# A change to a kernel

A Trainium2 kernel in raw Bass. Each change is traced through the code before it is run; then its result is given, and at the end why.

## The inputs

From the reference program:

~~~python
kernel_name = 'mk_flamingo_gated_d2_seqx_r4_b286a4'
~~~

The reference program's inputs, by name, type and shape:

~~~text
x: float32 [4, 1024, 256]
ctx_1024: float32 [4, 77, 256]
mask_BxS_ff1: float32 [4, 1024]
mask_BxS2_ik0: int32 [4, 77]
g_xattn: float32 [2]
g_ffn: float32 [2]
L0_xattn_Ws: float32 [256, 256]
L0_xattn_W: float32 [256, 256]
L0_xattn_w: float32 [256, 1]
L0_xattn_b: float32 [1, 256]
L0_xattn_Wcw: float32 [1, 256]
L0_xattn_bcw: float32 [1]
L0_xattn_Wcb: float32 [1, 256]
L0_xattn_bcb: float32 [1]
L0_ffn_W: float32 [256, 256]
L0_ffn_b: float32 [256]
L0_ffn_lora_down: float32 [4, 100]
L0_ffn_lora_up: float32 [50, 4]
L0_ffn_down_aux: float32 [100, 256]
L0_ffn_up_aux: float32 [256, 50]
L1_xattn_Wq: float32 [256, 256]
L1_xattn_bq: float32 [256]
L1_xattn_Wk: float32 [256, 256]
L1_xattn_bk: float32 [256]
L1_xattn_Wv: float32 [256, 256]
L1_xattn_bv: float32 [256]
L1_xattn_Wo: float32 [256, 256]
L1_xattn_bo: float32 [256]
L1_ffn_router_w: float32 [16, 256]
L1_ffn_bias: float32 [16]
L1_ffn_gate_w: float32 [16, 256, 256]
L1_ffn_up_w: float32 [16, 256, 256]
L1_ffn_down_w: float32 [16, 256, 256]
L1_ffn_sh_gate_w: float32 [256, 512]
L1_ffn_sh_up_w: float32 [256, 512]
L1_ffn_sh_down_w: float32 [512, 256]
~~~

## The kernel

This version passes the check below. Parts that the changes do not touch are left out, as marked.

~~~python
from contextlib import ExitStack
from dataclasses import dataclass
import numpy as np
import concourse.bass as bass
from concourse import mybir
F32 = mybir.dt.float32
F16 = mybir.dt.float16
I32 = mybir.dt.int32
ALU = mybir.AluOpType
ACT = mybir.ActivationFunctionType
AX = mybir.AxisListType.X
P = 128
D = 256
KC = D // P
B, S, TXT = 4, 1024, 77
TOK = 512
NT = TOK // P
STEPS = B * S // TOK
# ... lines 19 to 27 left out
E, NG, EPG, TOPG, TOPK = 16, 4, 4, 2, 4
EX = E + 2
# ... lines 30 to 32 left out
HRING = 3
SETS = 2 * GRP
SLOTS = 3 * EX
# ... lines 36 to 43 left out
PRELUDE0 = [42, 43, 45, 47, 53]
PHASES = [NORM1, NORM1 + 1, NORM1T, FEAT, COPY]
BUSY = (10, 12, 18, 20, 31, 32, 33, 36, 37, 42, 48)
BUSY1 = (2, 12, 22, 24, 26, 28, 29, 31, 32, 33, 37)
TANH_SLOTS, TANH_SLOTS1 = ([i for i in range(1, SLOTS - 2) if i not in busy][:SETS] for busy in (BUSY, BUSY1))
KV0 = 20
KV_AT = {0: 0, 1: 1, 2: 2, 7: 3}
AHEAD = [b for s, b in KV_AT.items() if b and s < 2 * b + 1]
class Tile:
    def __init__(self, t):
        self.t, self.half = t, t % HALVES
    def at(self, per, k):
        return self.t * per + k
    def batch_at(self, per, k):
        return self.t // HALVES * per + k
    def batch(self):
        return self.t // HALVES
GROUPS = STEPS // 2
CHUNKS = 2 * NT
BLOCKS = 48
NPAIR = BLOCKS // 2
ROWS_G = BLOCKS * P
WORDS = NPAIR
PLACE = 4
XS = 47
SCATTER = 6
# ... lines 70 to 76 stand in the diff
D_LN2T, D_LIN, D_LN3T, D_Q, D_QLO, D_PEAK, D_SC, D_PV, D_OT, D_WO, D_LN4T = 0, 1, 0, 1, 1, 0, 0, 0, 1, 1, 0
P_SC = 1
D_SOFT, A_EXP, D_EXP, A_FILM, D_FILM = 0, 0, 0, 0, 0
D_COPY = 0
ADD_LAG = 9
ROWS_RING = 6
PIECES = 12
COMB_AT = [(6 * SLOTS, 5), (8 * SLOTS, 5), (10 * SLOTS, 5)]
@dataclass
class Unit:
    n: int
    at: int
    routed: bool
    tile: int = 0
    e: int = 0
    f: int = 0
    g: int = 0
    pair: int = 0
    r: int = 0
    entries: tuple = ()
    y_ps: tuple = ()
    y_used: tuple = ()
    bank: int = 0
    stored: int = 0
    late: bool = False
    kept: int = 0
def plan():
    units = []
    nxt = [0] * GROUPS
    def routed(s, u, g):
        p = nxt[g]
        nxt[g] += 1
# ... lines 109 to 124 stand in the diff
    freed = []
    for n, v in enumerate(units):
        v.n = n
        if v.routed:
            v.entries = (entries, entries + 1)
        elif v.f:
            v.entries = (entries,)
        entries += len(v.entries)
        v.bank = len(freed)
        v.late = v.routed and v.at >= LATE
        if v.routed or v.f:
            v.y_ps = (y_ps + 1, y_ps + 2)
            y_ps += 2
        if v.late:
            y_kept += 1
            v.kept = y_kept
            freed.append((True, y_kept))
        elif v.routed:
            y_used += 1
            v.y_used = (y_used,)
            freed.append((False, y_used))
        elif v.f:
            v.y_used = (y_used + 1, y_used + 2)
            y_used += 2
            freed += [(False, y_used - 1), (False, y_used)]
        if v.routed:
            stored[4 * v.late + n % 4] += 16
            v.stored = stored[4 * v.late + n % 4]
    assert nxt == [NPAIR] * GROUPS
    return units, freed
LATE = STEPS * SLOTS
# ... lines 156 to 170 left out
def scatter_slot(n, s):
    return SCATTER + (n // 4 * 3 if s < STEPS else n // 2)
# ... lines 173 to 180 left out
def preludes(i, sc):
    if sc is None or sc.t == STEPS - 1:
# ... lines 183 to 192 left out
def build(nc, a, out):
    ctx = ExitStack()
    with ctx:
# ... lines 196 to 204 left out
        y_dram = [nc.dram_tensor(f"y_rows{n}", [ROWS_G, D], F32, kind="Internal").ap() for n in range(GROUPS)]
        x_part = nc.dram_tensor("x_part", [STEPS, P, NT * D], F32, kind="Internal").ap()
# ... lines 207 to 236 left out
        xT_hi, xT_lo = sb("xT_hi", [P, KC, TOK], F16), sb("xT_lo", [P, KC, TOK], F16)
        eT_hi, eT_lo = sb("eT_hi", [P, KC, TOK], F16), sb("eT_lo", [P, KC, TOK], F16)
# ... lines 239 to 258 left out
        before = sb("before", [P, P], F16)
        ones = sb("ones", [P, P], F16)
        iota = sb("iota", [P, BLOCKS])
        grank = sb("grank", [P, CHUNKS, E])
        gw = sb("gw", [P, CHUNKS, E])
        sel = sb("sel", [P, CHUNKS, E], F16)
        slot_i = sb("slot_i", [P, 3, CHUNKS, TOPK], I32)
        wk = sb("wk", [P, 3, CHUNKS, TOPK])
# ... lines 267 to 300 left out
        pick = xn_flat[:, 0:TOPK * P].rearrange("p (k c e) -> p k c e", k=TOPK, c=CHUNKS)
        pick_w = xn_flat[:, TOPK * P:2 * TOPK * P].rearrange("p (k c e) -> p k c e", k=TOPK, c=CHUNKS)
        p0 = 2 * PAIRS
        over = work[:, p0:p0 + E * 8].rearrange("p (e j) -> p e j", e=E)
        lows = work[:, p0 + 128:p0 + 384].rearrange("p (e f) -> p e f", e=E)
        dest = work[:, p0 + 384:p0 + 512].rearrange("p (c e) -> p c e", c=CHUNKS)
        share, nblk, first, past = (work[:, p0 + 512 + E * n:p0 + 512 + E * (n + 1)] for n in range(4))
        slot_f = work[:, p0 + 576:p0 + 608].rearrange("p (c k) -> p c k", c=CHUNKS)
        owner = work[0:1, p0 + 608:p0 + 608 + BLOCKS]
        K_ahead = xg[:, :, :, :].rearrange("p a b c -> p (a b c)")[:, 0:2 * KC * PAIRS].rearrange("p (a k n) -> p a k n", a=2, k=KC)
        V_ahead = down[:, :, :, :, :].rearrange("p a b c d -> p (a b c d)")[:, 0:2 * PCH * KC * P].rearrange(
            "p (m a k n) -> p m a k n", m=PCH, a=2, k=KC)
        kv_dram = [nc.dram_tensor(f"kv_rows{b}", [P, 2 * KC * (PAIRS + PCH * P)], F16, kind="Internal").ap() for b in AHEAD]
        k_rows = [t[:, 0:2 * KC * PAIRS].rearrange("p (a k n) -> p a k n", a=2, k=KC) for t in kv_dram]
        v_rows = [t[:, 2 * KC * PAIRS:].rearrange("p (m a k n) -> p m a k n", m=PCH, a=2, k=KC) for t in kv_dram]
        rows_ring = [tanh_tiles[:, n // 2, 2 * (n % 2):2 * (n % 2) + 2].rearrange("p a (k d) -> p (a k) d", k=2) for n in range(2 * (HRING - 1))]
        rows_ring += [xscan[:, :, :], feat[:, :, :].rearrange("p c (k d) -> p (c k) d", k=2)]
        y_late = [tanh_tiles[:, HRING - 1, n] for n in range(4)]
        def store_rows(eng, v):
            rows = y_dram[v.g][v.pair * 2 * P:(v.pair + 1) * 2 * P, :].rearrange("(b p) d -> p b d", p=P)
            eng.dma_start(rows, y_rows(v).rearrange("p (b d) -> p b d", b=2)).then_inc(y_stored[4 * v.late + v.n % 4], 16)
        def y_rows(v):
            return y_late[v.n % 4] if v.late else y_out[v.n % 4]
        stage = [tile[:, n, :] for n in range(2)]
        stage += [down[:, n].rearrange("p a b c -> p (a b c)").bitcast(F32) for n in range(4)]
        stage += [xg[:, n].rearrange("p a b -> p (a b)").bitcast(F32) for n in range(2)]
# ... lines 327 to 332 stand in the diff
        psY = ctx.enter_context(nc.psum_tensor("psY", [P, 2, 512], F32))
        RHO = 2
        consts = sem("consts")
        x_loaded = [sem("x_loaded0"), sem("x_loaded1")]
        xscan_loaded = sem("xscan_loaded")
        part_stored = [sem("part_stored0"), sem("part_stored1")]
        xc_loaded = [sem("xc_loaded0"), sem("xc_loaded1")]
        xc_stored = [sem("xc_stored0"), sem("xc_stored1")]
        gathered, added, final_stored = sem("gathered"), sem("added"), sem("final_stored")
        rows_got = [sem(f"rows_got{n}") for n in range(ROWS_RING)]
        w_stored, w_lin_loaded, w_scan_loaded = sem("w_stored"), sem("w_lin_loaded"), sem("w_scan_loaded")
        xs_hi, xs_done = sem("xs_hi"), sem("xs_done")
        sel_ready, pos_ps, pos_read = sem("sel_ready"), sem("pos_ps"), sem("pos_read")
        slots_ready, ids_ready, scattered = sem("slots_ready"), sem("ids_ready"), sem("scattered")
        zero_filled = sem("zero_filled")
        xg_loaded = [sem(f"xg_loaded{n}") for n in range(XGRING)]
        y_stored = [sem(f"y_stored{n}") for n in range(8)]
        place_chain, add_chain = sem("place_chain"), sem("add_chain")
        ctx_loaded, text_loaded, wc_loaded, lora_loaded, rows_loaded = (
            sem(n) for n in ("ctx_loaded", "text_loaded", "wc_loaded", "lora_loaded", "rows_loaded"))
        small_loaded = [sem(f"small_loaded{n}") for n in range(6)]
        stage_loaded = [sem(f"stage_loaded{n}") for n in range(RING)]
        split_done = sem("split_done")
        down_stored = [sem(f"down_stored{n}") for n in range(4)]
        setup_pe, setup_dve, setup_act, setup_chain, pool_chain = (
            sem(n) for n in ("setup_pe", "setup_dve", "setup_act", "setup_chain", "pool_chain"))
# ... lines 359 to 364 left out
        xT_ps = sem("xT_ps")
        hi_ready = sem("hi_ready")
        lo_ready = sem("lo_ready")
# ... lines 368 to 408 left out
        def run(prelude, slot):
# ... lines 410 to 412 left out
            for s in range(LAST + 1):
                for i in range(SLOTS):
                    slot(i, s, Tile(s) if s < STEPS else None, Tile(s - 1) if 0 < s <= STEPS else None)
            for i in range(FINAL):
                slot(i, LAST + 1, None, None)
        def place_due(i, s):
            g = (s - 3) // 2
            return g if i == PLACE and s % 2 and 0 <= g < GROUPS else None
        def chunk_due(i, s, lag):
            for g, (start, every) in enumerate(COMB_AT):
                late = s * SLOTS + i - start - lag(g)
                if late >= 0 and late % every == 0 and late // every < CHUNKS:
                    return g, late // every, g * CHUNKS + late // every
            return None
        def gathers_before(n):
            return TOPK * ((n - CHUNKS) // ROWS_RING)
        def buffer(n):
            return (n - CHUNKS) % ROWS_RING
# ... lines 431 to 445 left out
        def _(sp):
# ... lines 447 to 450 left out
            def load_scan(st):
                if st.t:
                    sp.wait_ge(xn_scan, st.at(1, 0))
                if st.t == STEPS - 1:
                    sp.wait_ge(added, CHUNKS)
# ... lines 456 to 508 left out
            def slot(i, s, sc, st):
                T = s * SLOTS + i
                if st and i == 2:
                    if st.t == 0:
                        sp.wait_ge(w_stored, 64)
                    sp.wait_ge(feat_ps, min(s + 1, STEPS))
# ... lines 515 to 521 left out
                if st and i == 26 and s <= STEPS - 2:
# ... lines 523 to 541 left out
                if v and v.routed:
                    if v.r == 0:
                        sp.wait_ge(kv_saved, 48 * len(AHEAD))
                    if v.pair == 0:
                        sp.wait_ge(scattered, 16 * CHUNKS * TOPK * (v.g + 1))
# ... lines 547 to 574 left out
                if sc and 1 <= sc.t < STEPS - 1 and i == (44 if sc.t == STEPS - 2 else 3):
                    load_scan(Tile(s + 1))
                if 2 <= s < STEPS and i == 38:
# ... lines 578 to 580 left out
                if 2 <= s < STEPS and i == 43:
# ... lines 582 to 590 left out
                if due:
                    g, c, n = due
                    sp.wait_ge(added, n + 1)
                    sp.dma_start(ov[2 * g + c // NT][:, c % NT], xc[:, n % 2]).then_inc(xc_stored[n % 2], 16)
            run(None, slot)
            for c in range(CHUNKS):
                sp.wait_ge(added, (GROUPS - 1) * CHUNKS + c + 1)
                sp.dma_start(ov[2 * GROUPS - 2 + c // NT][:, c % NT], x[:, c // NT, c % NT]).then_inc(final_stored, 16)
            for n in range(2):
                sp.wait_ge(xc_stored[n], 16 * ((GROUPS - 1) * CHUNKS // 2))
            sp.wait_ge(final_stored, 16 * CHUNKS)
        @block.gpsimd
        def _(pool):
# ... lines 604 to 639 left out
            def gather(n):
                g, c = n // CHUNKS, n % CHUNKS
                if n >= CHUNKS + ROWS_RING:
                    pool.wait_ge(added, n - ROWS_RING + 1)
                dst = rows_ring[buffer(n)] if g else xscan
                for k in range(TOPK):
                    pool.indirect_dma_start(dst[:, k], None, y_dram[g],
                                            bass.IndirectOffsetOnAxis(ap=slot_i[:, g % 3, c, k:k + 1], axis=0)).then_inc(
                        rows_got[buffer(n)] if g else gathered, 16)
            def keep_pace(i, s):
                if s < STEPS:
                    pool.wait_ge(rho_part, rho_by(s, i - 1))
                elif s <= LAST:
                    pool.wait_ge(up_ps, ups_by(s * SLOTS + i - 3))
            def slot(i, s, sc, st):
                T = s * SLOTS + i
                if 2 <= s < STEPS + 2 and i == 0:
# ... lines 657 to 666 left out
                if st and i == XS:
                    mine = xs[:, st.half]
                    pool.wait_ge(xn_ready, st.at(3, 3))
                    if st.t >= 2:
                        pool.wait_ge(scattered, 16 * CHUNKS * TOPK * (st.t // 2))
# ... lines 672 to 675 left out
                if s % 2 and 0 <= g < GROUPS and i >= SCATTER:
# ... lines 677 to 684 left out
                    mine = [n for n in range(CHUNKS * TOPK) if scatter_slot(n, s) == i]
                    if mine:
                        keep_pace(i, s)
                    for n in mine:
                        c, k = n // TOPK, n % TOPK
# ... lines 690 to 692 left out
                if due:
                    g, c, n = due
                    if c == 0:
# ... lines 696 to 700 left out
                        else:
                            pool.wait_ge(rho_part, STEPS * SETS)
                    if g == 0 and n:
                        pool.wait_ge(added, n)
# ... lines 705 to 720 left out
            for m, count in enumerate(group_stored(GROUPS - 1)):
                pool.wait_ge(y_stored[m], count)
            for c in range(CHUNKS):
                gather((GROUPS - 1) * CHUNKS + c)
        @block.tensor
        def _(pe):
# ... lines 727 to 761 left out
                    for k in range(KC):
                        turn(psE[:, 2, 384 + k * E:384 + (k + 1) * E], rw_rows[0:E, k, :], E)
                    pe.matmul(psF[0:4, 0, 0:D], lora_dT[0:100, :], down_aux[0:100, :], start=True, stop=True).then_inc(setup_pe, 1)
                if part == 3:
                    pe.wait_ge(setup_dve, 4)
                    pe.matmul(psF[0:50, 0, 0:D], lora_uT[0:4, 0:50], lora1[0:4, :], start=True, stop=True).then_inc(setup_pe, 1)
                if part == 4:
                    pe.wait_ge(setup_dve, 5)
                    pe.wait_ge(small_loaded[1], 16)
                    wnat = small_stage[1].rearrange("p (o d) -> p o d", o=2)
                    for k in range(KC):
                        pe.matmul(psY[:, k, 0:D], lora2[0:50, k * P:(k + 1) * P], up_auxT[0:50, :], start=True, stop=False)
                        for o in range(2):
                            last = pe.matmul(psY[:, k, o * P:(o + 1) * P], wnat[:, o, k * P:(k + 1) * P], ident[:, :],
                                             start=False, stop=o == 1)
                    last.then_inc(setup_pe, 1)
            owners = {}
            def routed_product(out_, w_hi, w_lo, e, f, v, b):
                mine = slice(b * P, (b + 1) * P)
                n = v.r % XGRING
                return product(out_, [(w_hi[:, bass.ds(e, 1), k, f * P:(f + 1) * P].rearrange("p o d -> p (o d)"),
                                       w_lo[:, bass.ds(e, 1), k, f * P:(f + 1) * P].rearrange("p o d -> p (o d)"),
                                       xg[:, n, k, mine], xg[:, n, KC + k, mine]) for k in range(KC)])
            def gate_up(v, bank, w_hi, w_lo):
                if v.routed:
                    for b in range(2):
                        for f in range(2):
# ... lines 789 to 796 stand in the diff
                word = pe.value_load(ids[0:1, v.g % 2, v.pair:v.pair + 1])
                owners[v.n] = [pe.snap((word >> (4 * b)) & 15, min_val=0, max_val=E - 1) for b in range(2)]
                for e in owners[v.n]:
                    for c in range(2 * KC):
                        pe.lower_val((e * (KC * D) + c * P) * 2)
            def gate(v):
                if v.n == 0:
                    pe.wait_ge(split_done, len(staged))
                if v.n >= 2:
                    pe.wait_ge(g_done, v.n - 1)
                if v.routed:
                    pe.wait_ge(xg_loaded[v.r % XGRING], 16 * (v.r // XGRING + 1))
                else:
                    pe.wait_ge(lo_ready, Tile(v.tile).at(8, 8))
                gate_up(v, 2 * v.n % 3, gate_hi, gate_lo).then_inc(gate_ps, 1)
            def up(v):
                if v.n >= 1:
                    pe.wait_ge(silu_done, v.n)
                gate_up(v, (2 * v.n + 1) % 3, up_hi, up_lo).then_inc(up_ps, 1)
                owners.pop(v.n, None)
            def down_part(v, b):
                if b == 0:
                    low_wait(pe, v.n)
                bank = v.bank if v.routed else v.bank + b
                if bank >= 2 and (b == 0 or not v.routed):
                    late, count = FREED[bank - 2]
                    if late:
# ... lines 824 to 840 left out
            def positions():
                chosen = sel[:, :, :].rearrange("p c e -> p (c e)")
                width = CHUNKS * E
                pe.matmul(psF[:, 1, 0:width], before[:, :], chosen, start=True, stop=False)
                for c in range(1, CHUNKS):
                    pe.matmul(psF[:, 1, c * E:width], ones[:, :], chosen[:, 0:width - c * E], start=False, stop=c == CHUNKS - 1)
                for c in range(CHUNKS):
                    last = pe.matmul(psF[:, 1, width:width + E], ones[:, :], sel[:, c], start=c == 0, stop=c == CHUNKS - 1)
# ... lines 849 to 862 left out
            def prelude(j, st):
# ... lines 864 to 872 left out
                if j == FEAT:
# ... lines 874 to 878 left out
                    for c in range(KC):
                        last = product(psF[:, c], [(W0h[:, k, c * P:(c + 1) * P], W0l[:, k, c * P:(c + 1) * P],
                                                    xT_hi[:, k], xT_lo[:, k]) for k in range(KC)])
# ... lines 882 to 893 left out
            def slot(i, s, sc, st):
                T = s * SLOTS + i
# ... lines 896 to 947 left out
                if i == SOFT:
                    pe.wait_ge(rhoT_ready, st.at(1, 1))
                    if st.t < STEPS - 1:
# ... lines 951 to 956 left out
                if i == LN2T:
# ... lines 958 to 962 left out
                    transpose_x(xT_ps)
                if i == LIN:
                    pe.wait_ge(lo_ready, st.at(8, 2))
                    if st.t:
                        pe.wait_ge(w_lin_loaded, 16 * 2 * st.t)
                    for t in range(NT):
                        last = product(psF[:, t // 2, t % 2 * D:t % 2 * D + D],
                                       [(xT_hi[:, k, t * P:(t + 1) * P], xT_lo[:, k, t * P:(t + 1) * P],
# ... lines 971 to 973 left out
                if i == LN3T:
                    pe.wait_ge(xn_ready, st.at(3, 2))
                    transpose_x(xT_ps)
                if i == QPROJ:
                    pe.wait_ge(lo_ready, st.at(8, 4))
                    pe.wait_ge(w_scan_loaded, 16 * min(2 * st.t + 1, 2 * STEPS - 2))
                    for c in range(KC):
                        product(psF[:, c], [(Wqh[:, k, c * P:(c + 1) * P], Wql[:, k, c * P:(c + 1) * P],
                                             xT_hi[:, k], xT_lo[:, k]) for k in range(KC)]).then_inc(q_ps, 1)
# ... lines 983 to 1019 left out
                    c = PV.index(i)
                    pe.wait_ge(p_lo_ready, st.at(2 * PCH, PCH * (c + 1)))
                    for t in range(NT):
                        cut, col = slice(t * P, (t + 1) * P), t % 2 * (P + HC)
                        for k in range(PCH):
                            rows = ROWS[k]
                            pe.matmul(psF[:, t // 2, col:col + P + HC], p_hi[0:rows, k, cut], V_hi[0:rows, k, c],
                                      start=k == 0, stop=False)
                            pe.matmul(psF[:, t // 2, col:col + P], p_hi[0:rows, k, cut], V_lo[0:rows, k, c],
                                      start=False, stop=False)
                            last = pe.matmul(psF[:, t // 2, col:col + P + HC], p_lo[0:rows, k, cut], V_hi[0:rows, k, c],
                                             start=False, stop=k == PCH - 1)
                    last.then_inc(pv_ps, 1)
                if i == OT:
                    pe.wait_ge(o_ready, st.at(2, 2))
                    transpose_x(xT_ps)
                if i == WO:
                    pe.wait_ge(lo_ready, st.at(8, 6))
                    pe.wait_ge(w_lin_loaded, 16 * (2 * st.t + 1))
                    for t in range(NT):
                        last = product(psF[:, t // 2, t % 2 * D:t % 2 * D + D],
                                       [(xT_hi[:, k, t * P:(t + 1) * P], xT_lo[:, k, t * P:(t + 1) * P],
                                         Woh[:, k, :], Wol[:, k, :]) for k in range(KC)])
                        if t % 2:
                            last.then_inc(wo_ps, 1)
                if i == LN4T:
                    pe.wait_ge(xn_ready, st.at(3, 3))
# ... lines 1047 to 1055 stand in the diff
        @block.scalar
        def _(act):
            def high_half(dst, ready, per, n, st, done, last=0):
                if on_dve(last, st):
                    return
                for c in range(KC):
                    act.wait_ge(ready, st.at(per, 2 * n + c + 1))
                    act.copy(dst[:, c], psF[:, c]).then_inc(done, 1)
            def prelude(j, st):
                if j == NORM1T:
                    high_half(xT_hi, xT_scan, 2, 0, st, hi_scan, last=2)
            def scan(i, st):
                for s in range(SETS):
                    if i == tanh_slots(st)[s]:
                        g, c = s // 2, s % 2
                        if s == 0:
                            act.wait_ge(feat_ready, st.at(1, 1))
                        if s == 6 and st.t == 0:
                            act.wait_ge(rows_loaded, 128)
                            act.activation(gains[:, :], gains[:, :], ACT.Tanh).then_inc(setup_act, 1)
                        js = range(min(4, TXT - 4 * g))
                        n = st.at(SETS, s)
                        if n >= HRING:
                            act.wait_ge(rho_part, n - HRING + 1)
                        for j in js:
                            col = st.batch() * TXT + 4 * g + j
                            act.activation(tanh_tiles[:, n % HRING, j], feat[:, c], ACT.Tanh,
                                           bias=text_bias[:, c, col:col + 1]).then_inc(h_ready, 1)
            def slot(i, s, sc, st):
                T = s * SLOTS + i
# ... lines 1086 to 1113 left out
                if v and v.late:
                    if v.kept == 1:
                        act.wait_ge(rho_part, STEPS * SETS)
# ... lines 1117 to 1125 left out
                if i == SOFT + 1 + A_EXP:
                    act.wait_ge(sm_sub, st.at(1, 1))
                    act.activation(sm[:, 2], sm[:, 1], ACT.Exp).then_inc(sm_exp, 1)
                if i == FILM + A_FILM:
                    act.wait_ge(film_in, st.at(1, 1))
                    for n in range(2):
                        last = act.activation(film[:, n], film[:, n], ACT.Tanh, bias=bc_row[:, n:n + 1])
                    last.then_inc(film_ready, 1)
                if i == LN2T + A_LN2T:
                    high_half(xT_hi, xT_ps, 8, 0, st, hi_ready)
                if i == LN3T + A_LN3T:
                    high_half(xT_hi, xT_ps, 8, 1, st, hi_ready)
                if i == QPROJ + A_Q and not on_dve(0, st):
                    for c in range(KC):
                        act.wait_ge(q32_ready, st.at(2, c + 1))
                        act.copy(qT_hi[:, c], xn_t[:, c]).then_inc(q_hi, 1)
                if i == PEAKT + A_PEAKT:
                    act.wait_ge(peakT_ps, st.at(1, 1))
                    act.mul(peakT[0:32, :], psF[0:32, 0], -1.0).then_inc(peakT_ready, 1)
                for m in range(2 * PCH):
                    if i == SCORE_SLOTS[m] + A_SC:
                        k, rows = m % PCH, ROWS[m % PCH]
                        act.wait_ge(sc_ps, st.at(2 * PCH, m + 1))
                        if m >= 2:
                            act.wait_ge(p_lo_ready, st.at(2 * PCH, m - 1))
                        act.activation(p32[0:rows, m % 2], psF[0:rows, k % 2], ACT.Exp).then_inc(p_ready, 1)
# ... lines 1152 to 1160 stand in the diff
                                   scale=0.5).then_inc(score_ready, 1)
            run(prelude, slot)
        @block.vector
        def _(dve):
            su = Chain(dve, setup_chain)
            fr = Chain(dve, front_chain)
            rc = Chain(dve, route_chain)
            sn = Chain(dve, scan_chain)
            kv = Chain(dve, kv_chain)
            pl = Chain(dve, place_chain)
            ad = Chain(dve, add_chain)
            def split(ch, hi, lo, src):
                ch.link(dve.tensor_copy(hi, src))
                return dve.tensor_tensor(lo, src, hi, ALU.subtract)
            su.link(dve.memset(coef_w[:, :, :], 0.0))
            su.link(dve.memset(coef_b[:, :, :], 0.0))
            su.link(dve.memset(text_mask[:, :, :], -3e38))
            def by_slot(dst, src, op):
                whole = TXT // 4
                d = dst.rearrange("p (j i) -> p i j", j=4)
                op(d[:, 0:whole, :], src[:, 0:4 * whole].rearrange("p (i j) -> p i j", j=4))
                su.link(op(d[:, whole, 0:TXT - 4 * whole], src[:, 4 * whole:TXT]))
            def setup(part):
                if part == 0:
                    dve.wait_ge(setup_pe, 1)
                    dve.tensor_copy(ctxT, psE[:, 0:KC, 0:B * TXT]).then_inc(setup_dve, 1)
# ... lines 1187 to 1268 left out
            def low_half(hi, lo, ready, per, n, st, done, turned=xT_ps, last=0):
                for c in range(KC):
                    if on_dve(last, st):
                        dve.wait_ge(turned, st.at(per, 2 * n + c + 1))
                        dve.tensor_copy(hi[:, c], psF[:, c]).then_inc(ready, 1)
                    dve.wait_ge(ready, st.at(per, 2 * n + c + 1))
                    dve.tensor_tensor(lo[:, c], psF[:, c], hi[:, c], ALU.subtract).then_inc(done, 1)
# ... lines 1276 to 1321 left out
            def choose(st):
# ... lines 1323 to 1325 left out
                dve.tensor_scalar(sel[:, mine], grank[:, mine], float(TOPK), None, ALU.is_lt).then_inc(sel_ready, 1)
                rc.link(dve.tensor_scalar(rs[:, 8], grank[:, mine], float(TOPK), None, ALU.is_lt))
# ... lines 1328 to 1334 left out
            def place(g):
                n = g % 2
                cols = CHUNKS * E
# ... lines 1338 to 1346 left out
                dve.scalar_tensor_tensor(out=dest, in0=first.unsqueeze(1).to_broadcast([P, CHUNKS, E]), scalar=float(P),
                                         in1=psF[:, 1, 0:cols].rearrange("p (c e) -> p c e", c=CHUNKS),
# ... lines 1349 to 1358 left out
                if g >= 3:
                    dve.wait_ge(added, CHUNKS * (g - 2))
                two = owner.rearrange("p (w b) -> p w b", b=2)
                dve.scalar_tensor_tensor(out=ids[0:1, n], in0=two[:, :, 1], scalar=float(E), in1=two[:, :, 0],
                                         op0=ALU.mult, op1=ALU.add).then_inc(ids_ready, 1)
                dve.wait_ge(pos_read, g + 1)
                for k in range(TOPK):
                    dve.scalar_tensor_tensor(out=pick[:, k], in0=grank[:, :, :], scalar=float(k), in1=dest,
                                             op0=ALU.is_equal, op1=ALU.mult)
                    last = dve.scalar_tensor_tensor(out=pick_w[:, k], in0=grank[:, :, :], scalar=float(k), in1=gw[:, :, :],
                                                    op0=ALU.is_equal, op1=ALU.mult)
                pl.link(last)
                pl.link(dve.tensor_reduce(slot_f.rearrange("p c k -> p k c"), pick, AX, ALU.add))
                dve.tensor_copy(slot_i[:, g % 3], slot_f).then_inc(slots_ready, 1)
                pl.link(dve.tensor_reduce(wk[:, g % 3].rearrange("p c k -> p k c"), pick_w, AX, ALU.add))
            def add_shared(v, b):
                dve.wait_ge(y_ps, v.y_ps[b])
                if v.e > E:
                    dve.wait_ge(y_used, OF_S[v.tile, E, 1].y_used[b])
                xt = x[:, v.tile % 2, 2 * b:2 * b + 2].rearrange("p t d -> p (t d)")
                dve.scalar_tensor_tensor(out=xt, in0=psY[:, (v.bank + b) % 2], scalar=sh_scale[:, 0:1], in1=xt,
                                         op0=ALU.mult, op1=ALU.add).then_inc(y_used, 1)
            def keep_rows(v):
                dve.wait_ge(y_ps, v.y_ps[1])
                dve.tensor_copy(y_out[v.n % 4], psY[:, v.bank % 2]).then_inc(y_used, 1)
            def add_rows(dst, rows, g, c):
                for k in range(TOPK):
                    last = dve.scalar_tensor_tensor(out=dst, in0=rows[:, k], scalar=wk[:, g % 3, c, k:k + 1], in1=dst,
                                                    op0=ALU.mult, op1=ALU.add)
# ... lines 1388 to 1393 stand in the diff
                    moments(sn, xscan, scan_norm[:, st.half])
                if j == NORM1 + 1:
                    if st.t >= 2:
                        dve.wait_ge(xs_done, st.t - 1)
                    if st.t == 0:
                        setup(0)
                    normalise(sn, xscan, scan_norm[:, st.half], xn_scan)
                    if st.t == 0:
                        setup(6)
                if j == NORM1T:
                    low_half(xT_hi, xT_lo, hi_scan, 2, 0, st, lo_scan, turned=xT_scan, last=2)
                    if st.t == 0:
                        setup(1)
                if j == COPY:
                    if st.t:
                        dve.wait_ge(h_ready, st.at(2 * TXT, 0))
                    dve.wait_ge(feat_ps, st.at(1, 1))
                    dve.tensor_copy(feat[:, :, :], psF[:, 0:KC]).then_inc(feat_ready, 1)
            def scan(i, st):
                if st.t == 0:
                    if i in (0, 3, 6, 10):
                        setup((0, 3, 6, 10).index(i) + 2)
                    for n in range(len(staged) * i // (SLOTS - 3), min(len(staged) * (i + 1) // (SLOTS - 3), len(staged))):
                        split_expert(n)
            def slot(i, s, sc, st):
                T = s * SLOTS + i
                v = began(T, ADD)
                if v and not v.routed and v.f:
                    add_shared(v, 0)
                v = began(T, KEEP)
                if v and v.routed and not v.late:
                    keep_rows(v)
                elif v and v.f:
                    add_shared(v, 1)
                v = began(T, LOW)
                if v and v.n >= FIRST_LATE:
                    n = v.n % 4
                    dve.wait_ge(ghi_done, v.n + 1)
                    dve.tensor_tensor(hid_lo[:, n], tile[:, v.n % 2], hid_hi[:, n], ALU.subtract).then_inc(glo_late, 1)
                v = began(T, PROD)
                if v:
                    n = v.n % 2
                    dve.wait_ge(silu_done, v.n + 1)
                    dve.wait_ge(up_ps, v.n + 1)
                    dve.tensor_tensor(tile[:, n], tile[:, n], psE[:, (2 * v.n + 1) % 3], ALU.mult).then_inc(g_done, 1)
                if st and i == 0:
                    dve.wait_ge(rho_part, st.at(SETS, SETS))
                    dve.tensor_copy(rhoT, psF[:, RHO]).then_inc(rhoT_ready, 1)
                if 2 <= s < STEPS + 2 and i == CHOOSE:
# ... lines 1443 to 1448 stand in the diff
                due = chunk_due(i, s, add_lag)
                if due:
                    g, c, n = due
                    dve.wait_ge(xc_loaded[n % 2], 16 * (n // 2 + 1))
                    if g:
                        dve.wait_ge(rows_got[buffer(n)], 16 * (gathers_before(n) + TOPK))
                    else:
                        dve.wait_ge(gathered, 16 * TOPK * (n + 1))
                    add_rows(xc[:, n % 2], rows_ring[buffer(n)] if g else xscan, g, c).then_inc(added, 1)
                if sc:
                    scan(i, sc)
                for phase, nx in preludes(i, sc):
                    prelude(phase, nx)
                kst, k0 = kv_stage(i, s)
                if kst and k0 == -2:
                    t0 = kst.batch() * TXT
                    for dst, src in ((ctx8_hi, ctxT_hi), (ctx8_lo, ctxT_lo)):
                        for k2 in range(KC):
                            s = src[:, k2, bass.ds(t0, TXT)].unsqueeze(1).to_broadcast([P, HC, TXT])
                            last = dve.tensor_copy(dst[:, k2], s)
                    last.then_inc(ctx8_ready, 1)
                if kst and 0 <= k0 < KVN:
                    for n in range(2 * k0, min(2 * (k0 + 1), 9)):
                        lo, hi, tmp = kv_parts(kst, n)
                        dve.wait_ge(kv_ps, kst.batch_at(9, n + 1))
                        if n == 0 and kst.batch() in AHEAD[1:]:
# ... lines 1475 to 1548 left out
                if i == LN2T + D_LN2T:
                    low_half(xT_hi, xT_lo, hi_ready, 8, 0, st, lo_ready)
                    fr.link(dve.tensor_tensor(xt, xt, b1_row[:, :].unsqueeze(1).to_broadcast([P, NT, D]), ALU.add))
                if i == LN3T + D_LN3T:
                    low_half(xT_hi, xT_lo, hi_ready, 8, 1, st, lo_ready)
# ... lines 1554 to 1562 left out
                            dve.tensor_copy(qT_hi[:, c], xn_t[:, c]).then_inc(q_hi, 1)
                        dve.wait_ge(q_hi, st.at(2, c + 1))
                        dve.tensor_tensor(qT_lo[:, c], xn_t[:, c], qT_hi[:, c], ALU.subtract).then_inc(q_lo, 1)
                for u in range(8):
                    if i == PEAK_SLOTS[u] + D_PEAK:
                        dve.wait_ge(peak_ps, st.at(8, u + 1))
                        dve.tensor_reduce(peak[:, u // 2, HC * (u % 2):HC * (u % 2 + 1)].rearrange("p (b h) -> p b h", b=2),
                                          psF[:, 0:2, 0:PH].rearrange("p b (h t) -> p b h t", t=TXT), AX,
                                          ALU.max).then_inc(peak_used, 1)
                if i == PEAKT:
                    fr.link(dve.tensor_tensor(xt, xt, bo_row[:, :].unsqueeze(1).to_broadcast([P, NT, D]), ALU.add))
                for m in range(2 * PCH):
                    if i == SCORE_SLOTS[m] + D_SC:
                        k, rows = m % PCH, ROWS[m % PCH]
                        dve.wait_ge(p_ready, st.at(2 * PCH, m + 1))
                        dve.tensor_copy(p_hi[0:rows, k], p32[0:rows, m % 2]).then_inc(p_hi_ready, 1)
                if i - D_PV in PV:
                    c = PV.index(i - D_PV)
                    dve.wait_ge(pv_ps, st.at(2, c + 1))
                    pv = psF[:, 0:2, 0:2 * (P + HC)].rearrange("p b (t n) -> p b t n", t=2)
                    iv = inv[:, c].rearrange("p (b t) h -> p b t h", b=2)
                    fr.link(dve.reciprocal(iv, pv[:, :, :, P:P + HC]))
                    for t in range(NT):
                        last = dve.tensor_tensor(xn_o[:, c, t], pv[:, t // 2, t % 2, 0:P].rearrange("p (h d) -> p h d", h=HC),
                                                 inv[:, c, t].unsqueeze(2).to_broadcast([P, HC, DH]), ALU.mult)
                    last.then_inc(o_ready, 1)
# ... lines 1589 to 1602 stand in the diff
          "L0_ffn_down_aux", "L0_ffn_up_aux", "L1_xattn_Wq", "L1_xattn_bq", "L1_xattn_Wk", "L1_xattn_bk",
          "L1_xattn_Wv", "L1_xattn_bv", "L1_xattn_Wo", "L1_xattn_bo", "L1_ffn_router_w", "L1_ffn_bias",
          "L1_ffn_gate_w", "L1_ffn_up_w", "L1_ffn_down_w", "L1_ffn_sh_gate_w", "L1_ffn_sh_up_w",
          "L1_ffn_sh_down_w"]
def kernel(**inputs):
    import concourse.bacc as bacc
    from concourse.bass_utils import run_bass_kernel_spmd
    nc = bacc.Bacc("TRN2", target_bir_lowering=False, num_devices=1, dynamic_dma_scratch_size=4096)
    arrays, args = {}, {}
    for name in INPUTS:
        v = np.ascontiguousarray(inputs[name])
        arrays[f"in_{name}"] = v
        args[name] = nc.dram_tensor(f"in_{name}", v.shape, mybir.dt.from_np(v.dtype), kind="ExternalInput").ap()
    out = nc.dram_tensor("out_x", (B, S, D), F32, kind="ExternalOutput").ap()
    build(nc, args, out)
    r = run_bass_kernel_spmd(nc, [arrays], core_ids=[0])
    return r.results[0]["out_x"]
~~~

## The check

Each version is built for the chip and then run in the instruction-level simulator with its race detector on. The run must end, and the outputs must be finite and agree with the reference within bounds. A version can fail by a data race, a semaphore race, a deadlock, NaN or inf, wrong values, a read of memory that it has not written, or a refusal by the build. The simulator fills memory that was never written with NaN and refuses most reads of bytes that still belong to an earlier tile.

## Change 1, to the kernel above

~~~diff
--- before.py
+++ after.py
@@ -70,7 +70,10 @@
 XGRING = 3
 COMB = 5
 LAST = STEPS + 2
-FINAL = 12
+LAST_SHARED = 18
+HELD = 2 * NT
+FINAL = 3 * (LAST_SHARED + HELD) + 12 - SLOTS
+LAST_ADD = 3 * (LAST_SHARED + HELD // 2) + 11 - SLOTS
 SILU, PROD, HIGH, LOW, DOWN, ADD, KEEP, STORE = 1, 2, 3, 5, 8, 9, 10, 11
 BEHIND = 2
 A_LN2T, A_LN3T, A_OT, A_LN4T, A_Q, A_PEAKT, A_SC = 0, 0, 0, 0, 1, 0, 0
@@ -109,16 +112,19 @@
         units.append(Unit(len(units), s * SLOTS + 3 * u, True, g=g, pair=p, r=g * NPAIR + p))
     for s in range(2, LAST + 1):
         for u in range(6, 10):
-            if s - 2 < STEPS:
+            if s - 2 < STEPS - 2:
                 j = u - 6
                 units.append(Unit(len(units), s * SLOTS + 3 * u, False, tile=s - 2, e=E + j // 2, f=j % 2))
         for u in range(18 if s > STEPS else 16):
-            if 6 <= u < 10 and s < LAST:
+            if 6 <= u < 10 and s < STEPS or 8 <= u < 12 and STEPS <= s < LAST:
                 continue
             behind, now = (s - 5) // 2, (s - 3) // 2
             g = now if s % 2 == 0 or u >= 12 else behind
             if 0 <= g < GROUPS and nxt[g] < NPAIR and s >= 2 * g + 3:
                 routed(s, u, g)
+    for n in range(HELD):
+        j = n % NT
+        units.append(Unit(len(units), LAST * SLOTS + 3 * (LAST_SHARED + n), False, tile=STEPS - 2 + n // NT, e=E + j // 2, f=j % 2))
     units.sort(key=lambda v: v.at)
     entries = y_ps = y_used = y_kept = bank = 0
     stored = [0] * 8
@@ -327,6 +333,8 @@
         small_stage = [xs[:, h, 2 * n:2 * n + 2].rearrange("p t d -> p (t d)").bitcast(F32) for h in range(2) for n in range(2)]
         small_stage += [t[:, :, :].rearrange("p k t -> p (k t)").bitcast(F32) for t in (eT_hi, eT_lo)]
         RING = len(stage)
+        def experts_in(t):
+            return (xT_hi, xT_lo) if t == STEPS - 1 else (eT_hi, eT_lo)
         wq_tmp, wo_tmp = (t[:, :, :].rearrange("p k t -> p (k t)").rearrange("p (h k d) -> p h k d", h=2, k=KC) for t in (qT_hi, qT_lo))
         psF = ctx.enter_context(nc.psum_tensor("psF", [P, 3, 512], F32))
         psE = ctx.enter_context(nc.psum_tensor("psE", [P, 3, 512], F32))
@@ -789,8 +797,9 @@
                             cols = slice((2 * b + f) * P, (2 * b + f + 1) * P)
                             last = routed_product(psE[:, bank, cols], w_hi, w_lo, owners[v.n][b], f, v, b)
                     return last
+                rows_hi, rows_lo = experts_in(v.tile)
                 return product(psE[:, bank], [(w_hi[:, v.e, k, v.f * P:(v.f + 1) * P], w_lo[:, v.e, k, v.f * P:(v.f + 1) * P],
-                                               eT_hi[:, k], eT_lo[:, k]) for k in range(KC)])
+                                               rows_hi[:, k], rows_lo[:, k]) for k in range(KC)])
             def addresses(v):
                 if v.pair == 0:
                     pe.wait_ge(ids_ready, v.g + 1)
@@ -1047,9 +1056,10 @@
                     transpose_x(xT_ps)
                 if i == ROUTE:
                     pe.wait_ge(lo_ready, st.at(8, 8))
+                    rows_hi, rows_lo = experts_in(st.t)
                     for t in range(NT):
                         last = product(psF[:, 0, t * E:(t + 1) * E],
-                                       [(eT_hi[:, k, t * P:(t + 1) * P], eT_lo[:, k, t * P:(t + 1) * P],
+                                       [(rows_hi[:, k, t * P:(t + 1) * P], rows_lo[:, k, t * P:(t + 1) * P],
                                          RWh[:, k, :], RWl[:, k, :]) for k in range(KC)])
                     last.then_inc(logit_ps, 1)
             run(prelude, slot)
@@ -1152,9 +1162,9 @@
                 if i == OT + A_OT:
                     high_half(xT_hi, xT_ps, 8, 2, st, hi_ready)
                 if i == LN4T + A_LN4T:
-                    if st.t:
+                    if 0 < st.t < STEPS - 1:
                         act.wait_ge(up_ps, OF_S[st.t - 1, EX - 1, 1].n + 1)
-                    high_half(eT_hi, xT_ps, 8, 3, st, hi_ready)
+                    high_half(experts_in(st.t)[0], xT_ps, 8, 3, st, hi_ready)
                 if i == ROUTE:
                     act.wait_ge(logit_ps, st.at(1, 1))
                     act.activation(rs[:, 0], psF[:, 0, 0:NT * E].rearrange("p (t e) -> p t e", t=NT), ACT.Tanh,
@@ -1388,6 +1398,10 @@
                     if k < TOPK - 1:
                         ad.link(last)
                 return last
+            def add_last(c):
+                n = (GROUPS - 1) * CHUNKS + c
+                dve.wait_ge(rows_got[buffer(n)], 16 * (gathers_before(n) + TOPK))
+                add_rows(x[:, c // NT, c % NT], rows_ring[buffer(n)], GROUPS - 1, c).then_inc(added, 1)
             def prelude(j, st):
                 if j == NORM1:
                     dve.wait_ge(xscan_loaded, st.at(16, 16))
@@ -1443,6 +1457,8 @@
                     ex = Tile(s - 2)
                     dve.wait_ge(ranked, ex.at(1, 1))
                     choose(ex)
+                if s > LAST and i >= LAST_ADD and i % 3 == 0 and (i - LAST_ADD) // 3 < NT:
+                    add_last((i - LAST_ADD) // 3)
                 g = place_due(i, s)
                 if g is not None:
                     place(g)
@@ -1589,14 +1605,12 @@
                 if i == OT + D_OT:
                     low_half(xT_hi, xT_lo, hi_ready, 8, 2, st, lo_ready)
                 if i == LN4T + D_LN4T:
-                    low_half(eT_hi, eT_lo, hi_ready, 8, 3, st, lo_ready)
+                    low_half(*experts_in(st.t), hi_ready, 8, 3, st, lo_ready)
                 if i in ROUTE_SLOTS:
                     route(ROUTE_SLOTS.index(i), st)
             run(prelude, slot)
-            for c in range(CHUNKS):
-                n = (GROUPS - 1) * CHUNKS + c
-                dve.wait_ge(rows_got[buffer(n)], 16 * (gathers_before(n) + TOPK))
-                add_rows(x[:, c // NT, c % NT], rows_ring[buffer(n)], GROUPS - 1, c).then_inc(added, 1)
+            for c in range(NT, CHUNKS):
+                add_last(c)
 INPUTS = ["x", "ctx_1024", "mask_BxS2_ik0", "g_xattn", "g_ffn",
           "L0_xattn_Ws", "L0_xattn_W", "L0_xattn_w", "L0_xattn_b", "L0_xattn_Wcw", "L0_xattn_bcw",
           "L0_xattn_Wcb", "L0_xattn_bcb", "L0_ffn_W", "L0_ffn_b", "L0_ffn_lora_down", "L0_ffn_lora_up",
~~~

### Trace

1. Diff inventory, in order.
 - Constants: `LAST_SHARED`, `HELD`, a longer `FINAL`, and `LAST_ADD`.
 - `plan()`: the shared units of tiles 6 and 7 leave steps 8 and 9 and are appended after step `LAST`. The skipped u range in steps 8 and 9 changes from 6..9 to 8..11.
 - `experts_in(t)`: `xT_hi, xT_lo` for tile 7, else `eT_hi, eT_lo`.
 - PE `gate_up` and `ROUTE`: operands come from `experts_in`.
 - ACT `LN4T`: destination from `experts_in`; the `up_ps` wait is dropped for tile 7.
 - DVE: `add_last(c)`; four calls in the final step at `LAST_ADD`, four after `run`; `low_half` destination from `experts_in`.

2. Numbers. STEPS = 8, NT = 4, CHUNKS = 8, GROUPS = 4, SLOTS = 54, LAST = 10, NPAIR = 24. HELD = 8. `FINAL` = 3*26+12-54 = 36. `LAST_ADD` = 3*22+11-54 = 23.

3. Does `assert nxt == [NPAIR] * GROUPS` still hold?
 - s=3 gives g0 4 units (u 12..15); s=4 gives 12, total 16; s=5 gives 8 (u 0..5, 10, 11), total 24, and g1 4.
 - s=6 gives g1 12; s=7 gives 8, total 24, and g2 4.
 - s=8 skips 8..11, so u 0..7 and 12..15 give g2 12, total 16.
 - s=9 gives u 0..7 to g2, total 24, and u 12..17 to g3, 6.
 - s=10 equals `LAST`, so nothing is skipped: 18, total 24. The assertion holds.

4. Held units sit at T = 594+3n, which is step 11, slots 0, 3, .., 21. The last routed unit is at 540+51 = 591, so spacing stays 3. The last stage of the last unit is at slot 21+11 = 32 at the latest, below 36, so no stage is cut off. `place_due` at s=11 gives g=4, rejected by `g < GROUPS`. `chunk_due` for group 2 ends at 540+35+9 = 584 for the adds, before step 11. The bodies of `began` and `kv_stage` are not printed.

5. Bookkeeping. `y_ps`, `y_used`, `bank`, `freed`, `kept` and `stored` are recomputed after the sort. Shared units with f=1 take two `y_ps`, two `y_used` and two freed entries, wherever they sit. `add_shared` and `down_part` read these fields, so moving the units is followed by the counts. Routed units at s>=8 all stay `late`.

6. Do the held units of tile 6 still find their input? eT of tile 6 is written at s=7. The next writer was `LN4T` of tile 7 at s=8; that now goes to xT. No later step has an `LN4T`, so eT stays until step 11. The PE wait `lo_ready >= 7*8` for tile 6 and 64 for tile 7 matches 8 increments a tile.

7. Who else writes xT after tile 7's `LN4T`? The writers are NORM1T in preludes and LN2T, LN3T, OT in `slot` with `st`. `preludes` tests `sc is None or sc.t == STEPS - 1` first, whose body is left out, but after tile 7 there is no further scan tile to prepare, and its NORM1T took place in step 6. At s=8 the st stages of tile 7 run in order, with LN4T last. From s=9 on st is None.

8. Is the overwrite of xT by `LN4T` ordered after the WO products that read it? ACT waits on `xT_ps`, raised by transposes that PE issues after WO. The Trainium skill's TensorE page says matmuls start and complete in program order, so the WO reads are over. `low_half` waits `hi_ready`, which follows. The old guard on `up_ps` protected eT from the previous tile's shared units; tile 7 does not write eT. For tile 6 the guard names tile 5's units, at s=7 slots 18..27, still in `plan`. Keeping it for tile 7 would have waited on step 11 units, so dropping it avoids a cycle.

9. `ROUTE` for tile 7 reads xT through the same helper after `lo_ready` 64. Without that edit the router would have seen tile 6; it is edited. `low_half(*experts_in(st.t), hi_ready, ...)` expands to hi, lo, then ready, matching the signature.

10. The residual x. The x_part store in SP is under `2 <= s < STEPS`, so it covers tiles 0..5; tiles 6 and 7 stay in SBUF until the final stores. `add_shared` for tile 6 is at step 11 slots 12, 13 and 18, 19; for tile 7 at 24, 25 and 30, 31. `add_last(0..3)` runs at 24, 27, 30, 33 on x[:, 0], after slot 19. `add_last(4..7)` runs after the loop on x[:, 1], after slot 31. SP stores chunk c after `added` reaches 24+c+1, by which time its shared parts are in.

11. Same-engine read after write: `add_last(0)` at slot 24 reads x[:, 0, 0], written at slot 18 by the e=17 `add_shared`. The DVE page warns that the per-op DRAIN does not make this safe. The `y_used` waits at 18 and 19 name only the e=16 counts. PE's wait on that `y_used` for the bank comes with tile 7's first down product, 609+8, slot 23, so `up_ps` does not carry it. `rows_got` depends on routed units only, all before the held ones. Is the read uncovered?

12. Another chain exists. At slot 20 DVE issues PROD of the unit at slot 18, raising `g_done`, after the write at 18. ACT forms the high half from that product, raising `ghi_done` (that ACT line is left out, but it must read the product). At slot 23, LOW of the same unit does `dve.wait_ge(ghi_done, v.n + 1)`, and LOW is printed ahead of the `add_last` call. The wait needs a DVE instruction later than the write to have completed on the in-order queue, the same inference as `pl.link(last)` after eight pick instructions. Covered.

13. `add_last(2)` at slot 30 reads the slot 19 write; the same chain covers it. `add_last(4)` reads the slot 30 write: `add_last(3)` at slot 33 has `ad.link` between its four instructions, each waiting for an instruction later than slot 31. Covered.

14. Deadlock? Gathers of group 3 start after the `y_stored` counts, met by stores near slot 8. Gather n waits `added >= n-5`: n=24 needs 19, n=29 needs 24, n=30 needs 25, n=31 needs 26. `add_last(0)` and `add_last(1)` need n=24 and 25 only. Pool has no work behind DVE slot 24 that those gathers need. PE's last down products wait on DVE's LOW at slot 26, behind a `rows_got` wait, but those gathers need nothing from them. No cycle.

15. Buffers of gathers 24..31: (n-8)%6 = 4, 5, 0, 1, 2, 3, 4, 5; xscan, feat and tanh tiles 0 and 1. Held units use hid, tile, psE and psY, not those. The last products use psE and psY only, so no PSUM bank is newly shared.

16. Weighing. Counts, lifetimes and guards agree in the printed lines. The riskiest new access is the read of x in `add_last(0)` at slot 24, closed by the `ghi_done` wait in LOW. What remains is hidden code for `low_wait`, `ups_by` and Pool pacing, which derive from `plan`. The forecast is that the version passes.

Verdict before the run: it passes the check (chance of passing: 83 in 100).

### Result

The version passed the check. It also gave the right result on a Trainium2 chip.

## Why change 1 passed

A near version deadlocked:

~~~text
DeadlockException: Deadlock detected!
simulate(): machine quiescent with 54 timeline(s) still parked — deadlock:
  core 0 I-1976: parked on SemWait { wait: SyncWait { sync_type: semaphore, id: 221, ant_name: Some("up_ps"), wait_mode: sem_ge_imm, wait_value: Some(89), wait_reg: None }, receive_overhead_ns: 0 }
  core 0 I-20492: parked on SemWait { wait: SyncWait { sync_type: semaphore, id: 187, ant_name: Some("lo_ready"), wait_mode: sem_ge_imm, wait_value: Some(64), wait_reg: None }, receive_overhead_ns: 29 }
~~~

From that version to this one:

~~~diff
--- before.py
+++ after.py
@@ -334,4 +334,6 @@
         small_stage += [t[:, :, :].rearrange("p k t -> p (k t)").bitcast(F32) for t in (eT_hi, eT_lo)]
         RING = len(stage)
+        def experts_in(t):
+            return (xT_hi, xT_lo) if t == STEPS - 1 else (eT_hi, eT_lo)
         wq_tmp, wo_tmp = (t[:, :, :].rearrange("p k t -> p (k t)").rearrange("p (h k d) -> p h k d", h=2, k=KC) for t in (qT_hi, qT_lo))
         psF = ctx.enter_context(nc.psum_tensor("psF", [P, 3, 512], F32))
@@ -796,6 +798,7 @@
                             last = routed_product(psE[:, bank, cols], w_hi, w_lo, owners[v.n][b], f, v, b)
                     return last
+                rows_hi, rows_lo = experts_in(v.tile)
                 return product(psE[:, bank], [(w_hi[:, v.e, k, v.f * P:(v.f + 1) * P], w_lo[:, v.e, k, v.f * P:(v.f + 1) * P],
-                                               eT_hi[:, k], eT_lo[:, k]) for k in range(KC)])
+                                               rows_hi[:, k], rows_lo[:, k]) for k in range(KC)])
             def addresses(v):
                 if v.pair == 0:
@@ -1054,7 +1057,8 @@
                 if i == ROUTE:
                     pe.wait_ge(lo_ready, st.at(8, 8))
+                    rows_hi, rows_lo = experts_in(st.t)
                     for t in range(NT):
                         last = product(psF[:, 0, t * E:(t + 1) * E],
-                                       [(eT_hi[:, k, t * P:(t + 1) * P], eT_lo[:, k, t * P:(t + 1) * P],
+                                       [(rows_hi[:, k, t * P:(t + 1) * P], rows_lo[:, k, t * P:(t + 1) * P],
                                          RWh[:, k, :], RWl[:, k, :]) for k in range(KC)])
                     last.then_inc(logit_ps, 1)
@@ -1159,7 +1163,7 @@
                     high_half(xT_hi, xT_ps, 8, 2, st, hi_ready)
                 if i == LN4T + A_LN4T:
-                    if st.t:
+                    if 0 < st.t < STEPS - 1:
                         act.wait_ge(up_ps, OF_S[st.t - 1, EX - 1, 1].n + 1)
-                    high_half(eT_hi, xT_ps, 8, 3, st, hi_ready)
+                    high_half(experts_in(st.t)[0], xT_ps, 8, 3, st, hi_ready)
                 if i == ROUTE:
                     act.wait_ge(logit_ps, st.at(1, 1))
@@ -1602,5 +1606,5 @@
                     low_half(xT_hi, xT_lo, hi_ready, 8, 2, st, lo_ready)
                 if i == LN4T + D_LN4T:
-                    low_half(eT_hi, eT_lo, hi_ready, 8, 3, st, lo_ready)
+                    low_half(*experts_in(st.t), hi_ready, 8, 3, st, lo_ready)
                 if i in ROUTE_SLOTS:
                     route(ROUTE_SLOTS.index(i), st)
~~~

The weak point is the life of `eT_hi`/`eT_lo`. Tile 6's shared units now run in step 11, at slots 0 to 9, but tile 7's `LN4T` in step 8 used to write the same buffers.

The near version kept `if st.t:` and its wait `OF_S[st.t - 1, EX - 1, 1].n + 1`. Recounted, 96 routed and 24 shared units come before the held ones, so that entry has n = 123 and the wait is for 124. PE raises `up_ps` to 124 only in step 11. It must first pass step 8's ROUTE, which waits `lo_ready` 64. The last two of those increments come from the `low_half` that follows ACT's blocked `high_half`.

The message prints PE's side, `lo_ready` at 64, likely ROUTE's wait. The printed wait at 89 is not ACT's 124. It is the count for n = 88, step 9's first unit, so likely another waiter stalled behind PE. ACT's own wait is not printed.

The passing version gives tile 7 its own buffers through `experts_in`, so `if 0 < st.t < STEPS - 1:` can drop the wait without losing tile 6's rows. PE issues the WO products before the transposes that raise `xT_ps`, and by the Trainium skill's TensorE page matmuls complete in program order, so the old readers of xT are done. The deciding rule, that an in-order engine cannot reach an increment behind its own wait, follows from the code.

The trace in hindsight. The forecast was right. Step 8 decided it: it named the dropped guard and the cycle that keeping it would close, which is the near version's deadlock. Steps 6, 7 and 9 closed the buffer's lifetime and its readers. The recounted unit totals, `added` thresholds and ring indices agree. Step 7 rested on the left-out body of `preludes`, step 10 on left-out lines of the x_part store, step 11 on PE's partly hidden `down_part`, and step 12 on ACT's hidden high-half line. The pass settles for the simulator that the pacing helpers `ups_by` and `low_wait` leave no deadlock; the chip run gave the right result.

To carry over. When work is moved later than the next write of its input buffer, compute the new count in the writer's guard and check whether the engine that raises it must first pass a wait on that write. If it must, one cure is to give the write another buffer, with every reader moved along and that buffer's old readers shown finished.
